# A change to a kernel

A Trainium2 kernel in raw Bass. Each change is traced through the code before it is run; then its result is given, and at the end why.

## The inputs

The reference program's inputs, by name, type and shape:

~~~text
x: float32 [4, 128, 512]
ctx_1024: float32 [4, 2048, 512]
mask_BxS2_bf1: bool [4, 2048]
mask_Bx1xS2_ik0: int32 [4, 1, 2048]
L0_xattn_ln_x_g: float32 [512]
L0_xattn_ln_x_b: float32 [512]
L0_xattn_ln_l_g: float32 [512]
L0_xattn_ln_l_b: float32 [512]
L0_xattn_qn_g: float32 [64]
L0_xattn_kn_g: float32 [64]
L0_xattn_Wq: float32 [512, 1024]
L0_xattn_Wkv: float32 [512, 2048]
L0_xattn_Wout: float32 [1024, 512]
L0_xattn_bout: float32 [512]
L0_attn_Wq: float32 [512, 2048]
L0_attn_Wk: float32 [512, 256]
L0_attn_Wv: float32 [512, 256]
L0_attn_Wo: float32 [1024, 512]
L0_ffn_Wr: float32 [512, 16]
L0_ffn_br: float32 [16]
L0_ffn_W1: float32 [16, 512, 1024]
L0_ffn_b1: float32 [16, 1024]
L0_ffn_W2: float32 [16, 1024, 512]
L0_ffn_b2: float32 [16, 512]
L1_xattn_Wq: float32 [512, 512]
L1_xattn_bq: float32 [512]
L1_xattn_Wk: float32 [512, 512]
L1_xattn_bk: float32 [512]
L1_xattn_Wv: float32 [512, 512]
L1_xattn_bv: float32 [512]
L1_xattn_Wo: float32 [512, 512]
L1_xattn_bo: float32 [512]
L1_attn_q_w: float32 [512, 512]
L1_attn_q_b: float32 [512]
L1_attn_k_w: float32 [512, 512]
L1_attn_k_b: float32 [512]
L1_attn_v_w: float32 [512, 512]
L1_attn_v_b: float32 [512]
L1_attn_pk_w: float32 [512, 512]
L1_attn_pk_b: float32 [512]
L1_attn_pv_w: float32 [512, 512]
L1_attn_pv_b: float32 [512]
L1_ffn_clip_x: float32 [1]
L1_ffn_clip_down: float32 [1]
L1_ffn_w_gate: float32 [1408, 512]
L1_ffn_w_up: float32 [1408, 512]
L1_ffn_w_down: float32 [512, 1408]
~~~

## The kernel

This version passes the check below. Parts that the changes do not touch are left out, as marked.

~~~python
from contextlib import ExitStack
import numpy as np
import concourse.bass as bass
from concourse import mybir
F32 = mybir.dt.float32
BF16 = mybir.dt.bfloat16
U8 = mybir.dt.uint8
I32 = mybir.dt.int32
ALU = mybir.AluOpType
ACT = mybir.ActivationFunctionType
AX = mybir.AxisListType
P = 128
B = 4
D = 512
C = D // P
TOK = B * P
# ... lines 17 to 21 left out
        self.eng, self.sem, self.base, self.n = eng, sem, 0, 0
# ... lines 23 to 63 left out
    def scalar(self, act, n=1):
        act.wait_ge(self.var_ready, n)
        act.activation(self.sd[:], self.var[:], ACT.Sqrt).then_inc(self.sd_ready, 1)
# ... lines 67 to 75 left out
def cross0_attend(nc, t, X, keep, sb, sem):
    ps = t["ps"]
    identf, identb, onesb = t["identf"], t["identb"], t["onesb"]
# ... lines 79 to 130 left out
    LT = early[:, 2 * B * D:4 * B * D].bitcast(F32).rearrange("p (c n) -> p c n", n=TOK)
# ... lines 132 to 167 left out
    max_mm, max_done, d_ready = sem("a0_max_mm"), sem("a0_max_done"), sem("a0_d_r")
# ... lines 169 to 235 left out
        for use in k_turn[n]:
            before_turn[use] = held_by
            held_by = ("turn", turn_index(*use) + 1)
        for use in ln_turn[n]:
# ... lines 240 to 262 left out
    with nc.Block() as block:
# ... lines 264 to 493 left out
        def _(act):
            def copies(n):
# ... lines 496 to 509 left out
                act.activation(kraw[:, G % 3, s % 4, :], src[:, 0:256], ACT.Copy)
                act.activation(sq[:, G % 2, s % 4, :], src[:, 0:256], ACT.Square)
                act.activation(v[:, n % VR, :, 0:DH0], heads(src[:, 256:512], DH0), ACT.Copy).then_inc(vhi_done, 1)
            def turned(u, j, pr):
# ... lines 514 to 517 left out
                act.activation(dst, src, ACT.Copy).then_inc(kthi_done, 1)
            def context(b, j, c):
# ... lines 520 to 525 left out
                act.activation(xf[:, x % 2, :], ps[:, KT, :], ACT.Identity, bias=bx[:, c:c + 1],
                               scale=gx[:, c:c + 1]).then_inc(ln_evac, 1)
                act.wait_ge(ln_evac, x + 1)
                hi = xs_hi[:, x % 2, :] if b else x_hi[:, c, j * 512:(j + 1) * 512]
                act.activation(hi, xf[:, x % 2, :], ACT.Copy).then_inc(xhi_done, 1)
            def exponent(m):
# ... lines 532 to 540 left out
                act.activation(p_hi[:, m % 3, :], p32[:, m % 2, :], ACT.Copy).then_inc(phi_done, 1)
            def weights_high(g):
                act.wait_ge(w_in[g % 2], 32 * (g // 2 + 1))
                act.activation(w_hi[:, :, g, :], wst[:, g % 2], ACT.Copy).then_inc(w_hi_done, 1)
            def latents_turned():
                act.wait_ge(lv_in, 32)
                for c in range(C):
                    act.wait_ge(l_tp, c + 1)
                    act.activation(LT[:, c, :], ps[:, bank_l(c), :], ACT.Identity, bias=bl[:, c:c + 1],
                                   scale=gl[:, c:c + 1]).then_inc(lt_done, 1)
                act.wait_ge(lt_done, C)
                for c in range(C):
                    act.activation(lt_hi[:, c, :], LT[:, c, :], ACT.Copy).then_inc(lt_hi_done, 1)
            def query_copy(k):
# ... lines 555 to 560 left out
                act.activation(q32[:, k // QN % 2, (k % QN) * 512:(k % QN + 1) * 512], ps[:, bank_m(k), :],
                               ACT.Copy).then_inc(q_cp, 1)
# ... lines 563 to 565 left out
            def query_high(b):
# ... lines 567 to 571 left out
                for i in range(2):
                    act.wait_ge(q_tp, 2 * b + i + 1)
                    act.activation(q_hi[:, b % 2, 4 * i:4 * i + 4, :].rearrange("p c n -> p (c n)"), ps[:, i, :],
                                   ACT.Copy, scale=gqk[:, 0:1]).then_inc(q_hi_done, 1)
# ... lines 576 to 579 left out
            for n in range(FIRST, LAST):
                if 0 <= n < N:
                    copies(n)
                for u, j, pr in k_turn[n]:
                    turned(u, j, pr)
# ... lines 585 to 603 left out
        def _(dve):
# ... lines 605 to 637 left out
            def maximum(u, j, h):
# ... lines 639 to 647 left out
                else:
# ... lines 649 to 654 left out
                    for i in range(4):
                        dve.tensor_scalar(Dg[:, i, :], identb[:], m4[:, i:i + 1], -1.0, ALU.mult, ALU.mult)\
                           .then_inc(d_ready, 1)
# ... lines 658 to 775 left out
        def _(pe):
            def turn_back(b, first, count):
# ... lines 778 to 785 left out
                for c in range(first, first + count):
                    pe.transpose(ps[:, 3 + c // 4, c % 4 * P:(c % 4 + 1) * P], back[:, b, c * P:(c + 1) * P], identf[:])\
# ... lines 788 to 830 left out
            def turn(u, j, pr):
# ... lines 832 to 834 left out
                for i in range(4 if j < 4 else 2):
                    tile = kraw[:, G % 3, i, pr * P:(pr + 1) * P] if j < 4 else kraw[:, G % 3, 0, i * P:(i + 1) * P]
                    last = pe.transpose(ps[:, KT, i * P:(i + 1) * P], tile, identf[:])
                last.then_inc(kt_tp, 1)
            def context(b, j, c):
# ... lines 840 to 842 left out
                for i in range(4):
                    last = pe.transpose(ps[:, KT, i * P:(i + 1) * P], xn(n)[:, i, c * P:(c + 1) * P], identf[:])
# ... lines 845 to 879 left out
            def less_maximum(u):
                m = NT0 * u
                pe.wait_ge(d_ready, 4 * (u + 1))
# ... lines 883 to 909 left out
            def turn_latents():
                pe.wait_ge(ln.done, 2 * B)
                for c in range(C):
                    for b in range(B):
                        last = pe.transpose(ps[:, bank_l(c), b * P:(b + 1) * P], L[:, b, c * P:(c + 1) * P], identf[:])
# ... lines 915 to 926 left out
            def query_turn(b):
# ... lines 928 to 930 left out
                for i in range(2):
                    for r in range(4):
                        p = 4 * i + r
                        last = pe.transpose(ps[:, i, r * P:(r + 1) * P], q32[:, b % 2, p * P:(p + 1) * P], identf[:])
# ... lines 935 to 970 left out
class Turn:
    def __init__(self, sem, tag, chunks, banks):
        self.chunks, self.banks = chunks, banks
        self.turned, self.copied = sem(f"{tag}_turned"), sem(f"{tag}_copied")
    def tensor(self, pe, ps, src, ident):
        nb = len(self.banks)
        for c in range(self.chunks):
# ... lines 978 to 982 left out
            last.then_inc(self.turned, 1)
    def scalar(self, act, ps, dst):
        for c in range(self.chunks):
            act.wait_ge(self.turned, c + 1)
            act.activation(dst[:, c, :], ps[:, self.banks[c % len(self.banks)], :], ACT.Copy)\
               .then_inc(self.copied, 1)
# ... lines 989 to 991 left out
FF = 1408
CF = FF // P
# ... lines 994 to 996 left out
NW = 2 * CF + C
def self0(nc, t, X, scale, keep, sb, sem):
    ps, identf, identb = t["ps"], t["identf"], t["identb"]
    NQ = HS * DS
    Hn = sb("s0_h", [P, B, D], F32)
    HT = sb("s0_ht", [P, C, TOK], F32)
# ... lines 1003 to 1007 left out
    qT = sb("s0_qt", [P, HS, TOK], F32)
    kT = sb("s0_kt", [P, KVS, TOK], F32)
# ... lines 1010 to 1018 left out
    raw = sb("s0_raw", [P, 2, CF, D], F32)
# ... lines 1020 to 1022 left out
    am = sb("s0_am", [P, CF], F32)
# ... lines 1024 to 1026 left out
    norm = Norm(sb, sem, "s0n")
# ... lines 1028 to 1036 left out
    o_mm, done, g_mul = sem("s0_o"), sem("s0_done"), sem("s0_gmul")
# ... lines 1038 to 1043 left out
    def chunks_after(k):
        if 5 <= k < 5 + CF:
            return [2 * (k - 5), 2 * (k - 5) + 1]
        return [2 * CF + k - 5 - CF] if k >= 5 + CF else []
    def width(n):
        return D if n < 2 * CF else FF
    def turned_chunk(n):
        return ps[:, 2 * (n % 2):2 * (n % 2) + 2, :].rearrange("p a b -> p (a b)").bitcast(BF16)[:, 0:width(n)]
    with nc.Block() as block:
        @block.sync
        def _(sp):
# ... lines 1055 to 1059 left out
            def store(n):
                sp.wait_ge(w_cp, n + 1)
                dst = t["fq_d"][:, n, :] if n < 2 * CF else t["fd_d"][:, n - 2 * CF, :]
# ... lines 1063 to 1065 left out
            sp.wait_ge(wq_ready, CF)
# ... lines 1067 to 1074 left out
        def _(act):
            def chunk_copy(n):
# ... lines 1077 to 1079 left out
                act.activation(wT[:, n % 3, 0:width(n)], turned_chunk(n), ACT.Copy).then_inc(w_cp, 1)
            norm.scalar(act)
            turn_h.scalar(act, ps, HT)
            for b in range(B):
                for n in range(NP):
# ... lines 1085 to 1087 left out
                    if n < 2:
                        act.activation(q[:, b, n * 512:(n + 1) * 512], src, ACT.Copy).then_inc(cp, 1)
                    elif n < 4:
                        act.activation(gate[:, b, (n - 2) * 512:(n - 1) * 512], src, ACT.Silu).then_inc(cp, 1)
                    else:
                        act.activation(kv[:, b, :], src, ACT.Copy).then_inc(cp, 1)
# ... lines 1094 to 1097 left out
            def turned(u):
# ... lines 1099 to 1101 left out
                act.activation(pT[:, u % 2, :], ps[:, 2 + u % 2, :], ACT.Copy).then_inc(pt_cp, 1)
            for u in range(U):
# ... lines 1104 to 1108 left out
                for g in range(GS):
                    act.activation(p32[:, u % 2, g * P:(g + 1) * P], ps[:, bank_s(u), g * P:(g + 1) * P], ACT.Exp,
                                   bias=nm[:, u % 2, g:g + 1], scale=DS ** -0.5,
                                   accum_out=sums[:, u % 4, g:g + 1]).then_inc(e_done, 1)
                if u >= 2:
                    turned(u - 2)
            turned(U - 2)
            turned(U - 1)
            turn_o.scalar(act, ps, qT)
        @block.vector
        def _(dve):
            step = Steps(dve, dve_step)
            norm.vector(dve, step, Hn, X)
# ... lines 1122 to 1131 left out
            for k in range(3):
                count, first = (CF, k * CF) if k < 2 else (C, 2 * CF)
                src, sc = (raw[:, k], scale["sw"][:, k]) if k < 2 else (raw_down, scale["swd"])
# ... lines 1135 to 1170 left out
            for b in range(B):
                dve.wait_ge(o_mm, b + 1)
# ... lines 1173 to 1175 left out
        def _(pe):
            def turn_chunk(n):
# ... lines 1178 to 1180 left out
                for c in range(width(n) // P):
                    last = pe.transpose(turned_chunk(n)[:, c * P:(c + 1) * P], wib[:, n % 2, c * P:(c + 1) * P],
                                        identb[:])
                last.then_inc(w_turn, 1)
            pe.wait_ge(norm.done, B)
            turn_h.tensor(pe, ps, Hn, identf)
# ... lines 1187 to 1203 left out
            turn_k.tensor(pe, ps, kv, identf)
            turn_q.tensor(pe, ps, q, identf)
# ... lines 1206 to 1215 left out
            def turn_p(u):
# ... lines 1217 to 1219 left out
                for g in range(GS):
                    last = pe.transpose(ps[:, 2 + u % 2, g * P:(g + 1) * P], p32[:, u % 2, g * P:(g + 1) * P],
                                        identf[:])
# ... lines 1223 to 1240 left out
            turn_o.tensor(pe, ps, q, identf)
            pe.wait_ge(turn_o.copied, HS)
            pe.wait_ge(wo_in, 16)
            for b in range(B):
# ... lines 1245 to 1247 left out
                last.then_inc(o_mm, 1)
E, HID = 16, 1024
CH = HID // P
OVER = 2 * TOK // P - 1
TILES = E + OVER
def experts(nc, t, X, sb, sem):
    ps, identf, onesb = t["ps"], t["identf"], t["onesb"]
    U32 = mybir.dt.uint32
    Hn = sb("e_h", [P, B, D], F32)
    HT = sb("e_ht", [P, C, TOK], F32)
# ... lines 1258 to 1273 left out
    cT = sb("e_ct", [E, TOK], F32)
# ... lines 1275 to 1303 left out
    norm = Norm(sb, sem, "en")
# ... lines 1305 to 1330 left out
    with nc.Block() as block:
# ... lines 1332 to 1372 left out
        def _(pool):
            pool.wait_ge(norm.done, B)
# ... lines 1375 to 1386 left out
        def _(act):
            def up_high(q, i):
# ... lines 1389 to 1391 left out
                act.activation(half(w_hi, q, 0, i), half(wst, q, 0, i), ACT.Copy).then_inc(w1hi, 1)
            def down_high(q, i):
# ... lines 1394 to 1396 left out
                act.activation(half(w_hi, q, 1, i), half(wst, q, 1, i), ACT.Copy).then_inc(w2hi, 1)
            def gathered(q):
# ... lines 1399 to 1401 left out
                act.activation(xe_hi[:, q % 2].rearrange("p c n -> p (c n)"), ps[:, GA, :], ACT.Copy).then_inc(xeh, 1)
# ... lines 1403 to 1409 left out
            def gelu_high(q, i):
# ... lines 1411 to 1413 left out
                act.activation(g_hi[:, q % 2, 4 * i:4 * i + 4, :], g32[:, 4 * i:4 * i + 4, :], ACT.Copy).then_inc(ghi, 1)
# ... lines 1415 to 1417 left out
            norm.scalar(act)
# ... lines 1419 to 1426 left out
            act.activation(cT[:], ps[0:E, 2, :], ACT.Copy).then_inc(ct_ready, 1)
# ... lines 1428 to 1449 left out
        def _(dve):
# ... lines 1451 to 1480 left out
            norm.vector(dve, step, Hn, X)
# ... lines 1482 to 1583 left out
        def _(pe):
# ... lines 1585 to 1622 left out
            pe.wait_ge(norm.done, B)
            turn.tensor(pe, ps, Hn, identf)
# ... lines 1625 to 1640 left out
            for b in range(B):
                last = pe.transpose(ps[0:E, 2, b * P:(b + 1) * P], comb[:, b, :], identf[:])
# ... lines 1643 to 1660 left out
def cross1_attend(nc, t, X, keep, sb, sem):
    ps, identf, identb, onesb = t["ps"], t["identf"], t["identb"], t["onesb"]
# ... lines 1663 to 1697 left out
    q_hi = keeprow[:, 1].rearrange("p (g n) -> p g n", n=TOK)
    q_lo = biasrow[:, 1].rearrange("p (g n) -> p g n", n=TOK)
# ... lines 1700 to 1713 left out
    norm = Norm(sb, sem, "a1n")
# ... lines 1715 to 1728 left out
    max_mm, max_done, d_ready = sem("a1_maxmm"), sem("a1_maxd"), sem("a1_dr")
# ... lines 1730 to 1755 left out
    with nc.Block() as block:
# ... lines 1757 to 1889 left out
        def _(act):
            def key_high(G):
# ... lines 1892 to 1896 left out
                act.activation(k_hi[:, G % 2, :], k32[:, G % 2, :], ACT.Copy).then_inc(khi_done, 1)
            def value_high(G):
# ... lines 1899 to 1901 left out
                act.activation(v[:, 4 * G % VR:4 * G % VR + 4, :, 0:DH1],
                               ps[:, VP, :].rearrange("p (i h d) -> p i h d", h=4, d=DH1), ACT.Copy).then_inc(vhi_done, 1)
            def maximum_row(u):
                act.wait_ge(row_mm, u + 1)
                act.activation(qs[3 * DH1:3 * DH1 + 1, u % 3, :], ps[3 * DH1:3 * DH1 + 1, bank_v(u), :], ACT.Copy)\
                   .then_inc(row_done, 1)
            def exponent(m):
# ... lines 1909 to 1917 left out
                act.activation(p_hi[:, m % 3, :], p32[:, m % 2, :], ACT.Copy).then_inc(phi_done, 1)
            def stack_slot_ones(i):
                act.activation(ks[3 * DH1:P, i].rearrange("p h (a n) -> p (h a) n", n=P),
                               onesb[3 * DH1:P, :].unsqueeze(1).to_broadcast([DH1, 16, P]), ACT.Copy)\
                   .then_inc(stack_ones, 1)
            norm.scalar(act)
            turn.scalar(act, ps, HT)
            for k in range(2):
                act.wait_ge(wk_in[k], 16)
                act.activation(w_hi[:, k], wst[:, k], ACT.Copy).then_inc(w_hi_done, 1)
# ... lines 1928 to 1930 left out
            for g in range(QUADS):
                act.wait_ge(q_mm, g + 1)
                act.activation(q32[:, g, :], ps[:, 4 + g, :], ACT.Identity, bias=bqs[:, g:g + 1],
                               scale=DH1 ** -0.5).then_inc(q_cp, 1)
            act.wait_ge(q_cp, QUADS)
            for g in range(QUADS):
                act.activation(q_hi[:, g, :], q32[:, g, :], ACT.Copy).then_inc(q_hi_done, 1)
# ... lines 1938 to 1955 left out
        def _(dve):
# ... lines 1957 to 1997 left out
            def maximum(u, j, h):
# ... lines 1999 to 2004 left out
                if (j, h) == (3, 3):
# ... lines 2006 to 2009 left out
                    for i in range(4):
                        dve.tensor_scalar(Dg[:, i, :], identb[:], m4[:, i:i + 1], -1.0, ALU.mult, ALU.mult)\
                           .then_inc(d_ready, 1)
# ... lines 2013 to 2040 left out
            norm.vector(dve, step, Hn, X)
# ... lines 2042 to 2093 left out
        def _(pe):
# ... lines 2095 to 2136 left out
            def maximum_row(u):
                pe.wait_ge(d_ready, 4 * (u + 1))
# ... lines 2139 to 2168 left out
            def turn_back(b, first, count):
# ... lines 2170 to 2177 left out
                for c in range(first, first + count):
                    pe.transpose(ps[:, KP, c * P:(c + 1) * P], back[:, b, c * P:(c + 1) * P], identf[:])\
# ... lines 2180 to 2195 left out
            pe.wait_ge(norm.done, B)
            turn.tensor(pe, ps, Hn, identf)
# ... lines 2198 to 2231 left out
def local1(nc, t, X, keep, sb, sem):
    ps, identf = t["ps"], t["identf"]
    Hn = sb("l_h", [P, B, D], F32)
    HT = sb("l_ht", [P, C, TOK], F32)
    PT_ = sb("l_pht", [P, C, TOK], F32)
# ... lines 2237 to 2245 left out
    qkp = sb("l_qkp", [P, 3, C, TOK], F32)
# ... lines 2247 to 2256 left out
    wT = sb("l_wT", [P, 2, TOK], F32)
    norm = Norm(sb, sem, "ln")
# ... lines 2259 to 2264 left out
    s_mm, m_ready, e_done, w_ready, w_turn, w_cp, o_mm, done = (
# ... lines 2266 to 2268 left out
    with nc.Block() as block:
# ... lines 2270 to 2278 left out
        def _(act):
            norm.scalar(act)
# ... lines 2281 to 2290 left out
            for k in range(2):
                act.wait_ge(w_turn, k + 1)
                act.activation(wT[:, k, :], ps[:, k, :], ACT.Copy).then_inc(w_cp, 1)
        @block.vector
        def _(dve):
            step = Steps(dve, dve_step)
            norm.vector(dve, step, Hn, X)
# ... lines 2298 to 2346 left out
            for b in range(B):
                dve.wait_ge(o_mm, b + 1)
# ... lines 2349 to 2351 left out
        def _(pe):
            pe.wait_ge(norm.done, B)
            turn.tensor(pe, ps, Hn, identf)
            pe.wait_ge(c_in, 7 * 16)
            for c in range(C):
                if c >= 2:
                    pe.wait_ge(pf_cp, c - 1)
                for b in range(B):
                    last = pe.matmul(ps[:, 6 + c % 2, b * P:(b + 1) * P], Hn[:, b, c * P:(c + 1) * P], prefix[:],
                                     start=True, stop=True)
                last.then_inc(pf_mm, 1)
            pe.wait_ge(turn.copied, C)
            for n in range(3 * C):
                k, o = n // C, n % C
                if o == 0:
                    pe.wait_ge(w_in[k], 16)
                if n == 2 * C:
                    pe.wait_ge(pf_cp, C)
                if n >= 2:
                    pe.wait_ge(f_cp, n - 1)
                for c in range(C):
                    last = pe.matmul(ps[:, 4 + n % 2, :], w[k][:, c, o * P:(o + 1) * P],
                                     (HT if k < 2 else PT_)[:, c, :], start=(c == 0), stop=(c == C - 1))
                last.then_inc(f_mm, 1)
            pe.wait_ge(f_cp, 3 * C)
            for k in range(2):
                for b in range(B):
                    tok = slice(b * P, (b + 1) * P)
                    for c in range(C):
                        last = pe.matmul(ps[:, k, tok], qkp[:, 0, c, tok], qkp[:, 1 + k, c, tok],
                                         start=(c == 0), stop=(c == C - 1))
                last.then_inc(s_mm, 1)
            for n in range(2 * B):
                k, b = n // B, n % B
                if b == 0:
                    pe.wait_ge(w_in[3 + k], 16)
                if n >= 6:
                    pe.wait_ge(v_cp, n - 5)
                for c in range(C):
                    last = pe.matmul(ps[:, bank_v(n), :], (HT, PT_)[k][:, c, b * P:(b + 1) * P], w[3 + k][:, c, :],
                                     start=(c == 0), stop=(c == C - 1))
                last.then_inc(v_mm, 1)
            for k in range(2):
                pe.wait_ge(w_ready, k + 1)
                for b in range(B):
                    last = pe.transpose(ps[:, k, b * P:(b + 1) * P], wt[:, k, b, :], identf[:])
                last.then_inc(w_turn, 1)
            pe.wait_ge(w_cp, 2)
            pe.wait_ge(v_cp, 2 * B)
            for b in range(B):
                tok = slice(b * P, (b + 1) * P)
                pe.matmul(ps[:, 4 + b, :], wT[:, 0, tok], vv[:, 0, b, :], start=True, stop=False)
                pe.matmul(ps[:, 4 + b, :], wT[:, 1, tok], vv[:, 1, b, :], start=False, stop=True).then_inc(o_mm, 1)
def ffn1(nc, t, X, scale, out, sb, sem):
    ps, identf, identb = t["ps"], t["identf"], t["identb"]
    sw, swd = scale["sw"], scale["swd"]
    wqt = sb("q_wqt", [P, 2 * CF, C, P], BF16)
    wdt = sb("q_wdt", [P, C, CF, P], BF16)
    wi = sb("q_wi", [P, 4, TOK], F32)
    Hn = sb("q_h", [P, B, D], F32)
    hq = sb("q_hq", [P, B, D], BF16)
    hqT = sb("q_hqt", [P, C, TOK], BF16)
    sx = sb("q_sx", [P, 8], F32)
    clip = sb("q_clip", [P, 2], F32)
    sg = sb("q_sg", [P, 2], F32)
    warm = sb("q_warm", [P, 2], F32)
    back = sb("q_back", [P, 1], F32)
    am = sb("q_am", [P, CF], F32)
    gs = sb("q_gs", [P, 2, CF], F32)
    act_g = sb("q_actg", [P, 2, TOK], F32)
    hid = sb("q_hid", [P, CF, TOK], F32)
    hidq = sb("q_hidq", [P, CF, TOK], BF16)
    y = sb("q_y", [P, B, D], F32)
    dd = sb("q_dd", [P, C, P], F32)
    srow = sb("q_srow", [P, D], F32)
    onesf = sb("q_ones", [P, P], F32)
    norm = Norm(sb, sem, "qn")
    w_in = [sem("q_w_in0"), sem("q_w_in1"), sem("q_w_in2")]
    gs_ready = sem("q_gsr")
    clip_in, out_sem = sem("q_clip_in"), sem("q_out")
# ... lines 2432 to 2443 stand in the diff
        @block.sync
        def _(sp):
            sp.dma_start(clip[:], t["clips"].rearrange("(a n) -> a n", a=1).broadcast_to([P, 2])).then_inc(clip_in, 16)
            for k in range(2):
                sp.dma_start(wqt[:, k * CF:(k + 1) * CF].rearrange("p i c n -> p i (c n)"),
                             t["fq_d"][:, k * CF:(k + 1) * CF, :]).then_inc(w_in[k], 16)
            sp.dma_start(wdt[:].rearrange("p c i n -> p c (i n)"), t["fd_d"]).then_inc(w_in[2], 16)
            for b in range(B):
                sp.wait_ge(added[b // 2], b % 2 + 1)
                sp.dma_start(out[b], X[:, b, :]).then_inc(out_sem, 16)
            sp.wait_ge(out_sem, 16 * B)
        @block.gpsimd
        def _(pool):
            pool.memset(back[:], -ROUND).then_inc(back_ready, 1)
            pool.memset(onesf[:], 1.0).then_inc(ones_ready, 1)
            for k in range(2):
                pool.wait_ge(am_ready, k + 1)
                pool.partition_all_reduce(sx[:, 2 + k:3 + k], sx[:, k:k + 1], P, bass.bass_isa.ReduceOp.max)\
                    .then_inc(am_all, 1)
                pool.wait_ge(am_all, k + 1)
            for b in range(2):
                pool.wait_ge(y_ready, b + 1)
                pool.tensor_tensor(X[:, b, :], X[:, b, :], y[:, b, :], ALU.add).then_inc(added[0], 1)
        @block.scalar
        def _(act):
# ... lines 2469 to 2489 stand in the diff
        @block.vector
        def _(dve):
            step = Steps(dve, dve_step)
            def quantise(k, src, first):
                step(dve.tensor_tensor(sx[:, 4 + k:5 + k], sx[:, 2 + k:3 + k], sg[:, k:k + 1], ALU.mult))
                step(dve.tensor_scalar(sx[:, 4 + k:5 + k], sx[:, 4 + k:5 + k], 1.0 / QMAX, TINY, ALU.mult, ALU.max))
                step(dve.reciprocal(sx[:, 6 + k:7 + k], sx[:, 4 + k:5 + k]))
                for i in range(len(src)):
                    x = first + i
                    if x >= 4:
                        dve.wait_ge(quantised, x - 3)
# ... lines 2501 to 2512 stand in the diff
            dve.tensor_scalar(gs[:], sw[:, :, 0, :], sx[:, 4:5], None, ALU.mult).then_inc(gs_ready, 1)
# ... lines 2514 to 2522 stand in the diff
            dve.tensor_reduce(sx[:, 1:2], am[:], AX.X, ALU.max).then_inc(am_ready, 1)
            dve.wait_ge(am_all, 2)
            quantise(1, [hid[:, i, :] for i in range(CF)], B)
            def scaled(b):
                dve.wait_ge(o_mm, b + 1)
                dve.scalar_tensor_tensor(y[:, b, :], ps[:, b, :], sx[:, 5:6], srow[:], ALU.mult, ALU.mult)\
                   .then_inc(y_ready, 1)
# ... lines 2530 to 2540 stand in the diff
            pe.wait_ge(d_ready, C)
            for c in range(C):
                last = pe.matmul(ps[:, 0, c * P:(c + 1) * P], onesf[:], dd[:, c, :], start=True, stop=True)
            last.then_inc(d_mm, 1)
            for b in range(B):
# ... lines 2546 to 2554 stand in the diff
                for k in range(2):
                    n = 2 * i + k
# ... lines 2557 to 2573 stand in the diff
            return ctx.enter_context(nc.sbuf_tensor(name, shape, dt))
        def sem(name):
            return ctx.enter_context(nc.semaphore(name))
        def stage(run, *args):
            sems = []
            def own_sem(name):
                sems.append(nc.alloc_semaphore(name=name))
                return sems[-1]
            with ExitStack() as own:
                run(nc, t, *args, lambda name, shape, dt: own.enter_context(nc.sbuf_tensor(name, shape, dt)), own_sem)
            nc.clear_and_free_semaphores(sems)
            nc.all_engine_barrier()
        t["ps"] = ctx.enter_context(nc.psum_tensor("ps", [P, 8, 512], F32))
        t["identf"] = sb("identf", [P, P], F32)
        t["identb"] = sb("identb", [P, P], BF16)
        t["onesb"] = sb("onesb", [P, P], BF16)
        t["lt_hi_d"] = nc.dram_tensor("lt_hi_d", (B, P, C, P), BF16, kind="Internal").ap()
        t["lt_lo_d"] = nc.dram_tensor("lt_lo_d", (B, P, C, P), BF16, kind="Internal").ap()
        t["q_hi_d"] = nc.dram_tensor("q_hi_d", (B, P, PAIRS, P), BF16, kind="Internal").ap()
        t["q_lo_d"] = nc.dram_tensor("q_lo_d", (B, P, PAIRS, P), BF16, kind="Internal").ap()
        t["xh_d"] = nc.dram_tensor("xh_d", (B, 4, P, C, 512), BF16, kind="Internal").ap()
        t["xl_d"] = nc.dram_tensor("xl_d", (B, 4, P, C, 512), BF16, kind="Internal").ap()
        t["ao_d"] = nc.dram_tensor("ao_d", (B, P, INNER), F32, kind="Internal").ap()
        t["k1h_d"] = nc.dram_tensor("k1h_d", (16 * B, P, 512), BF16, kind="Internal").ap()
        t["k1l_d"] = nc.dram_tensor("k1l_d", (16 * B, P, 512), BF16, kind="Internal").ap()
        t["q1h_d"] = nc.dram_tensor("q1h_d", (P, QUADS, TOK), BF16, kind="Internal").ap()
        t["q1l_d"] = nc.dram_tensor("q1l_d", (P, QUADS, TOK), BF16, kind="Internal").ap()
        t["oy_d"] = nc.dram_tensor("oy_d", (TILES * P, D), F32, kind="Internal").ap()
        t["fq_d"] = nc.dram_tensor("fq_d", (P, 2 * CF, D), BF16, kind="Internal").ap()
        t["fd_d"] = nc.dram_tensor("fd_d", (P, C, FF), BF16, kind="Internal").ap()
        t["ao1_d"] = nc.dram_tensor("ao1_d", (B, P, D), F32, kind="Internal").ap()
        eye_in, consts = sem("eye_in"), sem("consts")
        with nc.Block() as block:
            @block.sync
            def _(sp):
                sp.dma_start(t["identf"][:], t["eye"]).then_inc(eye_in, 16)
            @block.vector
            def _(dve):
                dve.memset(t["onesb"][:], 1.0).then_inc(consts, 1)
                dve.wait_ge(eye_in, 16)
                dve.tensor_copy(t["identb"][:], t["identf"][:]).then_inc(consts, 1)
                dve.wait_ge(consts, 2)
        X = sb("xa", [P, B, D], F32)
        scale = {"sw": sb("f_sw", [P, 2, 2, CF], F32), "swd": sb("f_swd", [P, 2, C], F32)}
        with ExitStack() as held:
            both = held.enter_context(nc.sbuf_tensor("w0", [P, 2, C, QUADS, 512], BF16))
            wq = both[:].rearrange("p a c g n -> p (a c g n)").bitcast(F32).rearrange("p (c n) -> p c n", c=C)
            keep = {"w_hi": both[:, 0], "w_lo": both[:, 1], "wq": wq, "wq_in": sem("s0_wq_in")}
            stage(cross0_attend, X, keep)
            stage(self0, X, scale, keep)
        stage(experts, X)
        with ExitStack() as held:
            c_hi = held.enter_context(nc.sbuf_tensor("c1_hi", [P, 2, C, S2], BF16))
            lw = c_hi[:].rearrange("p b c n -> p (b c n)").bitcast(F32).rearrange("p (k c n) -> p k c n", k=4, n=D)
            keep = {"c_hi": c_hi, "lw": lw, "lw_in": [sem(f"l_w_in{k}") for k in range(4)]}
            stage(cross1_attend, X, keep)
            stage(local1, X, keep)
        stage(ffn1, X, scale, out)
def constants():
    place = np.arange(P)
    half = RD // 2
    inv_freq = (1.0 / 10000.0 ** (np.arange(0, RD, 2, dtype=np.float32) / RD)).astype(np.float32)
    freqs = place.astype(np.float32)[:, None] * inv_freq[None, :]
    emb = np.concatenate([freqs, freqs], axis=-1)
    sin = np.sin(emb)
    sin[:, :half] = -sin[:, :half]
    same = place[:, None] // 32 == place[None, :] // 32
    return {
        "eye": np.eye(P, dtype=np.float32),
        "rope": np.stack([np.cos(emb), sin], axis=1).astype(np.float32),
        "prefix": (same & (place[:, None] <= place[None, :])).astype(np.float32),
        "inv_place": np.broadcast_to(1.0 / (place % 32 + 1.0), (P, P)).astype(np.float32),
        "ramp": np.broadcast_to(place.astype(np.float32)[None, :], (P, P)),
        "earlier": (place[:, None] < place[None, :]).astype(np.float32),
        "lower": (place[None, :] < place[:, None]).astype(np.float32),
        "shift": (place[None, :] == place[:, None] - 1).astype(np.float32),
    }
def columns(v):
    return np.asarray(v).reshape(-1, P).T
def kernel(**inputs):
# ... lines 2654 to 2690 left out
~~~

## The check

Each version is built for the chip and then run in the instruction-level simulator with its race detector on. The run must end, and the outputs must be finite and agree with the reference within bounds. A version can fail by a data race, a semaphore race, a deadlock, NaN or inf, wrong values, a read of memory that it has not written, or a refusal by the build. The simulator fills memory that was never written with NaN and refuses most reads of bytes that still belong to an earlier tile. The race detector takes semaphore waits and drains, with what follows from them, as order. Queue order serves between TensorE's matmuls and transposes, except in the row-tile case below; on another engine it does not order a compute instruction's write after an earlier compute instruction's read, whatever the distance. It also counts as data races, when nothing orders them, two engines on one PSUM bank and 32-partition quadrant, reads included; two matmuls from different row tiles of one tiling mode into one bank and quadrant; and two Pool instructions in which different Q7 cores both read or both write the same 16 partitions, the cores being counted from each operand's start partition. A wait on an engine's compute instruction covers its earlier compute instructions. Most reads of SBUF or PSUM bytes last written under another tensor's name are refused, padding included.

## Change 1, to the kernel above

~~~diff
--- before.py
+++ after.py
@@ -2432,12 +2432,15 @@
     dve_step = sem("q_dve")
     sg_done, back_ready, clipped, quantised = sem("q_sgd"), sem("q_back"), sem("q_clipped"), sem("q_quantised")
     am_ready, am_all = sem("q_amr"), sem("q_ama")
-    h_turn, h_cp = sem("q_ht"), sem("q_hc")
+    h_turn, h_cp = sem("q_ht"), [sem(f"q_hc{c}") for c in range(C)]
     g_mm, g_act, h_mul, o_mm, y_ready, done, d_ready, d_mm, ones_ready = (
         sem("q_gmm"), sem("q_gact"), sem("q_hmul"), sem("q_omm"), sem("q_yr"), sem("q_done"), sem("q_dr"),
         sem("q_dmm"), sem("q_onesr"))
     added = [sem("q_added0"), sem("q_added1")]
     PIECES = B + CF
+    EARLY = CF - 4
+    def bank_g(n):
+        return (6, 7, 4, 5)[n % 4]
     def psh():
         return ps[:, 4:6, :].rearrange("p a b -> p (a b)").bitcast(BF16)
     with nc.Block() as block:
@@ -2469,21 +2472,22 @@
             def lower(x, dst):
                 act.wait_ge(clipped, x + 1)
                 act.activation(dst, wi[:, x % 4, :], ACT.Identity, bias=back[:]).then_inc(quantised, 1)
+            norm.scalar(act)
             act.wait_ge(clip_in, 16)
             act.activation(sg[:], clip[:], ACT.Sigmoid).then_inc(sg_done, 1)
-            norm.scalar(act)
             act.activation(warm[:], clip[:], ACT.Silu)
             act.wait_ge(back_ready, 1)
             for b in range(B):
                 lower(b, hq[:, b, :])
-            act.wait_ge(h_turn, 1)
-            act.activation(hqT[:].rearrange("p c t -> p (c t)"), psh(), ACT.Copy).then_inc(h_cp, 1)
+            for c in range(0, C, 2):
+                act.wait_ge(h_turn, c + 1)
+                act.activation(hqT[:, c, :], psh()[:, c * TOK:(c + 1) * TOK], ACT.Copy).then_inc(h_cp[c], 1)
             act.wait_ge(gs_ready, 1)
             for i in range(CF):
                 act.wait_ge(g_mm, 2 * i + 2)
                 if i >= 2:
                     act.wait_ge(h_mul, i - 1)
-                act.activation(act_g[:, i % 2, :], ps[:, 4 + (2 * i) % 4, :], ACT.Silu, scale=gs[:, 0, i:i + 1])\
+                act.activation(act_g[:, i % 2, :], ps[:, bank_g(2 * i), :], ACT.Silu, scale=gs[:, 0, i:i + 1])\
                    .then_inc(g_act, 1)
             for i in range(CF):
                 lower(B + i, hidq[:, i, :])
@@ -2501,12 +2505,12 @@
                     step(dve.tensor_scalar(wi[:, x % 4, :], src[i], sx[:, 6 + k:7 + k], ROUND, ALU.mult, ALU.add))
                     dve.tensor_scalar(wi[:, x % 4, :], wi[:, x % 4, :], ROUND + QMAX, ROUND - QMAX - 1.0, ALU.min,
                                       ALU.max).then_inc(clipped, 1)
+            for c in range(C):
+                dve.tensor_scalar(dd[:, c, :], identf[:], swd[:, 0, c:c + 1], None, ALU.mult).then_inc(d_ready, 1)
             norm.vector(dve, step, Hn, X)
             dve.wait_ge(norm.done, B)
             dve.tensor_reduce(sx[:, 0:1], Hn[:].rearrange("p b d -> p (b d)"), AX.X, ALU.max,
                               apply_absolute_value=True).then_inc(am_ready, 1)
-            for c in range(C):
-                dve.tensor_scalar(dd[:, c, :], identf[:], swd[:, 0, c:c + 1], None, ALU.mult).then_inc(d_ready, 1)
             dve.wait_ge(am_all, 1)
             dve.wait_ge(sg_done, 1)
             quantise(0, [Hn[:, b, :] for b in range(B)], 0)
@@ -2514,9 +2518,12 @@
             dve.wait_ge(gs_ready, 1)
             dve.wait_ge(d_mm, 1)
             step(dve.tensor_copy(srow[:], ps[:, 0, :]))
+            for c in range(1, C, 2):
+                dve.wait_ge(h_turn, c + 1)
+                dve.tensor_copy(hqT[:, c, :], psh()[:, c * TOK:(c + 1) * TOK]).then_inc(h_cp[c], 1)
             for i in range(CF):
                 dve.wait_ge(g_act, i + 1)
-                dve.scalar_tensor_tensor(hid[:, i, :], ps[:, 4 + (2 * i + 1) % 4, :], gs[:, 1, i:i + 1],
+                dve.scalar_tensor_tensor(hid[:, i, :], ps[:, bank_g(2 * i + 1), :], gs[:, 1, i:i + 1],
                                          act_g[:, i % 2, :], ALU.mult, ALU.mult).then_inc(h_mul, 1)
                 dve.wait_ge(h_mul, i + 1)
                 step(dve.tensor_reduce(am[:, i:i + 1], hid[:, i, :], AX.X, ALU.max, apply_absolute_value=True))
@@ -2530,11 +2537,10 @@
             def add(b):
                 dve.wait_ge(y_ready, b + 1)
                 dve.tensor_tensor(X[:, b, :], X[:, b, :], y[:, b, :], ALU.add).then_inc(added[1], 1)
-            for b in range(3):
+            for b in range(B):
                 scaled(b)
-            add(2)
-            scaled(3)
-            add(3)
+                if b >= 2:
+                    add(b)
         @block.tensor
         def _(pe):
             pe.wait_ge(ones_ready, 1)
@@ -2546,9 +2552,9 @@
                 pe.wait_ge(quantised, b + 1)
                 for c in range(C):
                     o = c * TOK + b * P
-                    last = pe.transpose(psh()[:, o:o + P], hq[:, b, c * P:(c + 1) * P], identb[:])
-            last.then_inc(h_turn, 1)
-            pe.wait_ge(h_cp, 1)
+                    turned = pe.transpose(psh()[:, o:o + P], hq[:, b, c * P:(c + 1) * P], identb[:])
+                    if b == B - 1:
+                        turned.then_inc(h_turn, 1)
             pe.wait_ge(w_in[0], 16)
             pe.wait_ge(w_in[1], 16)
             for i in range(CF):
@@ -2557,17 +2563,23 @@
                     if n >= 4:
                         pe.wait_ge(h_mul, i - 1)
                     for c in range(C):
-                        last = pe.matmul(ps[:, 4 + n % 4, :], wqt[:, k * CF + i, c, :], hqT[:, c, :],
+                        if n == 0:
+                            pe.wait_ge(h_cp[c], 1)
+                        last = pe.matmul(ps[:, bank_g(n), :], wqt[:, k * CF + i, c, :], hqT[:, c, :],
                                          start=(c == 0), stop=(c == C - 1))
                     last.then_inc(g_mm, 1)
             pe.wait_ge(w_in[2], 16)
-            for i in range(CF):
+            for i in range(EARLY):
                 pe.wait_ge(quantised, B + i + 1)
                 for b in range(B):
+                    pe.matmul(ps[:, b, :], hidq[:, i, b * P:(b + 1) * P], wdt[:, :, i, :], start=(i == 0), stop=False)
+            for b in range(B):
+                for i in range(EARLY, CF):
+                    if b == 0:
+                        pe.wait_ge(quantised, B + i + 1)
                     last = pe.matmul(ps[:, b, :], hidq[:, i, b * P:(b + 1) * P], wdt[:, :, i, :],
-                                     start=(i == 0), stop=(i == CF - 1))
-                    if i == CF - 1:
-                        last.then_inc(o_mm, 1)
+                                     start=False, stop=(i == CF - 1))
+                last.then_inc(o_mm, 1)
 def build(nc, t, out):
     with ExitStack() as ctx:
         def sb(name, shape, dt):
~~~

### Trace

1. The hunks, in the diff's order.
 - Names: `h_cp` becomes four semaphores `q_hc0..3`. `EARLY = CF - 4` = 7. `bank_g(n)` maps n%4 to banks 6, 7, 4, 5.
 - ACT: `norm.scalar(act)` moves ahead of the `clip_in` wait. The single copy of `psh()` into `hqT` becomes copies of chunks 0 and 2. `Silu` reads `bank_g(2 * i)`.
 - DVE: the `dd` products move ahead of the norm. DVE copies chunks 1 and 3 into `hqT`. The `hid` product reads `bank_g(2 * i + 1)`. The `scaled`/`add` tail is reordered.
 - PE: `h_turn` rises on four transposes (b = 3). The single `h_cp` wait is replaced by per-chunk waits at n == 0. Gate and up outputs move to `bank_g`. The down product splits into i = 0..6 and i = 7..10.

2. `norm.scalar(act)` before `act.wait_ge(clip_in, 16)`. Could this close a cycle? The norm on DVE comes before `dve.wait_ge(sg_done, 1)`, so DVE does not need `sg` to feed the norm. `clip_in` comes from a DMA with no wait before it. ACT passes the norm, then produces `sg_done`, which DVE needs only afterwards. No cycle is visible here.

3. `dd` moved up. DVE reads `identf` and `swd`; `swd` belongs to `scale`, filled by an earlier stage that ends in `nc.all_engine_barrier()`. The four increments bring `d_ready` to 4, and PE's `pe.wait_ge(d_ready, C)` wants 4. PE also waits `ones_ready`. The `d_mm` product writes bank 0. DVE reads it after `dve.wait_ge(d_mm, 1)`. The down product writes bank 0 only after `quantised` reaches 5, which needs `clipped` from `quantise(1, ...)`, after DVE's `srow` copy and its step. This is ordered.

4. Layout of `psh()`. `ps[:, 4:6, :]` is 2 x 512 fp32, so 4096 bytes per partition, or 2048 bf16. Chunk c covers elements c*512 to c*512+511, which is 1024 bytes. Chunk 0 is bytes 0..1023 and chunk 1 is bytes 1024..2047, both in bank 4. Chunks 2 and 3 are both in bank 5. So each bank holds one ACT chunk and one DVE chunk.

5. The transposes. PE runs b = 0..3, with c = 0..3 inside. For b = 0, 1, 2 nothing is incremented. For b = 3 the order is:
 - c = 0, o = 384, bank 4, `h_turn` 1
 - c = 1, o = 896, bank 4, `h_turn` 2
 - c = 2, o = 1408, bank 5, `h_turn` 3
 - c = 3, o = 1920, bank 5, `h_turn` 4
 
 The Trainium skill's page "TensorE: Matmul & The Clock Gate" says matmuls start and end in program order, so `h_turn` >= c+1 does mean that all four blocks of chunk c are written. The data of each chunk is complete for its reader.

6. Question: is the bank quiet when ACT reads chunk 0? ACT runs `act.wait_ge(h_turn, c + 1)` with c = 0, so it waits for 1, then reads `psh()[:, 0:512]` in bank 4. That wait covers transposes up to (b = 3, c = 0). The next PE instruction, (b = 3, c = 1), writes o = 896..1023, also in bank 4. Its only possible gate is `pe.wait_ge(quantised, b + 1)`, passed before c = 0 of the same b, and nothing makes it wait for `h_cp[0]`. ACT does not wait for `h_turn` 2 before its first copy. So the write by PE and the read by ACT are on bank 4, all four quadrants, with no order between them. The skill's page "PSUM — Partial Sum Buffer" counts this pair as a collision even at disjoint columns of a bank.

7. Question: could ACT be held anyway by something else? Before this read ACT passes `back_ready`, then four `lower` calls. The last `lower` produces `quantised` 4, which releases PE's b = 3 group. ACT then stops only at `h_turn` >= 1. Nothing later than (3, 0) on PE is covered. The conflict stands. The same happens in bank 5: ACT's c = 2 waits for `h_turn` >= 3 while transpose (3, 3) writes bank 5 after it.

8. The two readers. DVE's c = 1 runs `dve.wait_ge(h_turn, c + 1)`, i.e. 2, then reads chunk 1 in bank 4. ACT reads chunk 0 in bank 4 after `h_turn` 1. Does DVE wait for `h_cp[0]`, or ACT for `h_cp[1]`? The DVE lines before the copy wait on `gs_ready` (its own), `d_mm` and `h_turn`; none comes from ACT's chunk copy. ACT waits on `gs_ready` only after its copies, and before them on nothing of DVE's later than `clipped`. The pair is unordered in bank 4, and chunks 2 and 3 give a like pair in bank 5. Reads against reads by two engines count too. DVE's chunk 1 read is ordered after (3, 1), so against PE it is clean; the fault there is with ACT.

9. Gate and up products. n = 0 writes bank 6, with `pe.wait_ge(h_cp[c], 1)` before each of c = 0..3. By n = 1 all four copies are complete, so n = 2 into bank 4 and n = 3 into bank 5 follow every `psh()` read. Does n = 0 itself meet a reader of bank 6? No printed access in this stage before it touches bank 6. For n = 4 (i = 2) PE waits for `h_mul` 1: DVE has read bank 7, and its product waited on `g_act` 1, so ACT has read bank 6. ACT's i = 0 read of bank 6 waits on `g_mm` 2, and bank 7's matmul is finished then. Last trip i = 10: n = 20 uses bank 6, n = 21 bank 7, after `h_mul` 9, which frees i = 8's banks (n = 16, 17, banks 6, 7). These agree.

10. Down product. Early part i = 0..6 starts each bank b at `start=(i == 0)`. The late part runs b = 0 for i = 7..10 with waits up to `quantised` 15, equal to B + CF; later b reuse them. `stop` falls at i = 10, and `o_mm` rises once per b to 4. `scaled(b)` reads bank b after `o_mm` b+1, while PE writes banks b+1 and up. Distinct banks close this one.

11. Tail: `scaled(2)`, `add(2)`, `scaled(3)`, `add(3)`, the same sequence as before. `add(2)` waits `y_ready` 3 and `add(3)` waits 4. Pool handles b = 0, 1. No wait is short.

12. Operands: each copy is [128, 512] bf16 from PSUM to SBUF, legal for ACT and DVE. `hqT[:, c, :]` is written wholly by one engine before PE reads it.

13. Weighing. Counts reach their waits and the values look right, so a hang or wrong values are not what the code points to. The ACT read of chunk 0 against PE's transpose (3, 1) in bank 4 is unordered on every schedule, and the ACT and DVE reads of one bank follow behind. The forecast is a data race by PSUM bank conflict.

Verdict before the run: it fails with a data race (chance of passing: 3 in 100).

### Result

The version failed with a data race.

~~~text
PsumBankConflict: PSUM bank conflict (core 0): Activation READ(ps) and the earlier PE WRITE(ps) both use PSUM bank 4, partitions 0-31, and nothing orders them: the earlier instruction is PE instruction #21389 and engine Activation is only synchronized with PE instructions through #21388.
Prior Instruction I-44162 :  PE Matmult out=[dt.bfloat16@ps_set+4992:[[8192, 128], [1, 128]]] in=[dt.bfloat16@identb_set:[[128, 128], [1, 128]], dt.bfloat16@q_hq_set+1664:[[2048, 128], [1, 128]]] start_tensor_calc=True stop_tensor_calc=True is_transpose=True tile_size=(128, 128) tile_position=(0, 0)  update:S[q_ht]++1
Current Instruction I-43906 : ACT Activation wait:S[q_ht]>=1 out=[dt.bfloat16@q_hqt_set:[[2048, 128], [1, 512]]] in=[dt.bfloat16@ps_set+4096:[[8192, 128], [1, 512]], 0, 1, 0] func=ActivationFunctionType.Copy  update:S[q_hc0]++1
~~~

## Trying a fix

Steps 6 and 7 found it: PE #21389, at `ps_set+4992`, is transpose (3, 1), one past the #21388 that ACT's `q_ht` >= 1 covers, in bank 4. Steps 7 and 8 give its siblings. Each engine needs a finished bank of its own.

~~~diff
--- before.py
+++ after.py
@@ -2480,6 +2480,6 @@
             for b in range(B):
                 lower(b, hq[:, b, :])
-            for c in range(0, C, 2):
-                act.wait_ge(h_turn, c + 1)
+            act.wait_ge(h_turn, C // 2)
+            for c in range(C // 2):
                 act.activation(hqT[:, c, :], psh()[:, c * TOK:(c + 1) * TOK], ACT.Copy).then_inc(h_cp[c], 1)
             act.wait_ge(gs_ready, 1)
@@ -2519,6 +2519,6 @@
             dve.wait_ge(d_mm, 1)
             step(dve.tensor_copy(srow[:], ps[:, 0, :]))
-            for c in range(1, C, 2):
-                dve.wait_ge(h_turn, c + 1)
+            dve.wait_ge(h_turn, C)
+            for c in range(C // 2, C):
                 dve.tensor_copy(hqT[:, c, :], psh()[:, c * TOK:(c + 1) * TOK]).then_inc(h_cp[c], 1)
             for i in range(CF):
~~~

ACT now copies chunks 0 and 1 from bank 4 after `h_turn` 2, while PE's last two transposes write bank 5. DVE copies chunks 2 and 3 from bank 5 after `h_turn` 4. Each `h_cp[c]` still rises once, and no wait closes a cycle. PE reuses banks 4 and 5 only after all four copies. The remaining risk is a second fault in the moved norm or the split down product, where steps 2 and 10 hold. Chance of passing: 93 in 100.

The patched version passed the check.

The pass confirms that one reader per finished bank closes the conflict; the two hunks were not tested apart, and the patched version was not run on a chip. It cures the fault and keeps the split between ACT and DVE and the four `h_cp` semaphores. It gives up the overlap of a copy with transposes into its own bank, and the alternating chunks. "Each engine needs a finished bank of its own" is too strong: two readers of one bank may be ordered instead, and PE may be made to wait for a read before its next write into that bank.

## Why change 1 failed

The deciding rule is the check's and that of the Trainium skill's page "PSUM — Partial Sum Buffer": two engines on one bank and quadrant need an order, even at disjoint columns, and reads count against reads. Before the change, one `h_turn` increment after the last transpose and a single ACT copy, followed by `pe.wait_ge(h_cp, 1)`, kept the engines apart. On a chip, an overlap would raise `PSUM_COLLISION` and may return wrong data, by the same page (not run).

The trace in hindsight. The forecast was right, and step 6 decided it. One statement in step 1 is false: the `scaled`/`add` tail is not reordered. The new loop issues the same sequence as before, as step 11 says, and the verdict does not rest on it. The similar ACT conflict in bank 5 (step 7) and the ACT and DVE reads of one bank (step 8) follow from the code but were not run to a report; the patched version has neither. Its pass also agrees with steps 9 to 11 on the gate banks, down product and tail, which the patch leaves as change 1 made them. Step 2 rested in part on the left-out body of the norm, and step 3 on left-out lines that fill `swd`.

To carry over. When one semaphore increment after a group of PSUM transposes is split per chunk, map each chunk to its bank and quadrants: order each engine's read there against every write by another engine, for instance by starting the reader once the last write is covered, and give chunks that share a bank and quadrant to one reading engine or order the readers.
